# A change to a kernel

A Trainium2 kernel in Tile. Each change is traced through the code before it is run; then its result is given, and at the end why.

## The inputs

From the reference program:

~~~python
kernel_name = 'mk_prb_d1_jaxref_r4_5d60d1'
~~~

The reference program's inputs, by name, type and shape:

~~~text
L0_attn_x: float32 [2, 4096, 512]
L0_attn_W_to_kv: float32 [128, 512]
L0_attn_W_compress: float32 [64, 128]
L0_attn_ln_gamma: float32 [64]
L0_attn_ln_beta: float32 [64]
L0_attn_W_q_comp: float32 [64, 64]
L0_attn_W_kv_comp: float32 [128, 64]
L0_attn_W_comp2lat: float32 [128, 64]
L0_attn_W_out_res: float32 [512, 128]
L0_attn_b_out_res: float32 [512]
L0_ffn_router_w: float32 [16, 512]
L0_ffn_gate_w: float32 [16, 512, 256]
L0_ffn_up_w: float32 [16, 512, 256]
L0_ffn_down_w: float32 [16, 256, 512]
L0_ffn_shared_gate_w: float32 [512, 512]
L0_ffn_shared_up_w: float32 [512, 512]
L0_ffn_shared_down_w: float32 [512, 512]
~~~

## The kernel

This version passes the check below.

~~~python
from contextlib import ExitStack
import concourse.bass as bass
import concourse.tile as tile
from concourse import mybir
from concourse.masks import make_identity
from concourse._compat import with_exitstack
F32 = mybir.dt.float32
I32 = mybir.dt.int32
U32 = mybir.dt.uint32
AF = mybir.ActivationFunctionType
ALU = mybir.AluOpType
AX = mybir.AxisListType
DRAM = bass.MemoryType.DRAM
PSUM = bass.MemoryType.PSUM
SP = mybir.EngineType.SP
ORDERED = {mybir.EngineType.PE, mybir.EngineType.DVE, mybir.EngineType.Activation}
P = 128
NB, T, D = 2, 4096, 512
NTOK = NB * T
NT = NTOK // P
NG = NTOK // 512
GPB = T // 512
NPR = T // 256
NPA = 7
DC = 64
NE, FE, FS = 16, 256, 512
TOPK = 2
EPS = 1e-5
NEG = -1e30
SCALE = 1.0 / 8.0
SB = 256
NPF = -(-(NTOK * TOPK - NE * (SB - 1)) // SB)
NBLK = (NTOK * TOPK + NE * (P - 1)) // P
NSG = NBLK - 2 * NPF
NU = NPF + NSG
NSLOT = NBLK * P
NTAIL = 6
WBUFS = 3
GBUFS = 6
@with_exitstack
def tile_mla_then_moe(
    ctx: ExitStack,
    tc: tile.TileContext,
    x: bass.AP,
    W_to_kv: bass.AP,
    W_compress: bass.AP,
    ln_gamma: bass.AP,
    ln_beta: bass.AP,
    W_q_comp: bass.AP,
    W_kv_comp: bass.AP,
    W_comp2lat: bass.AP,
    W_out_res: bass.AP,
    b_out_res: bass.AP,
    router_w: bass.AP,
    gate_w: bass.AP,
    up_w: bass.AP,
    down_w: bass.AP,
    shared_gate_w: bass.AP,
    shared_up_w: bass.AP,
    shared_down_w: bass.AP,
    rope: bass.AP,
    out: bass.AP,
):
    nc = tc.nc
    mm, tr = nc.tensor.matmul, nc.tensor.transpose
    V, S, G = nc.vector, nc.scalar, nc.gpsimd
    dram = ctx.enter_context(tc.tile_pool(name="dram", bufs=1, space=DRAM))
    xn_d = dram.tile([NTOK, D + TOPK], F32, name="xn_d")
    acc_d = dram.tile([NTOK, D], F32, name="acc_d")
    y_d = dram.tile([NSLOT, D], F32, name="y_d")
    order_d = [dram.tile([NE * NTOK, 1], F32, name=f"order_d{t}") for t in range(4)]
    ps = ctx.enter_context(tc.tile_pool(name="ps", bufs=2, space=PSUM))
    def psA(name):
        return ps.tile([P, 2, 512], F32, tag="A", name=name)
    def psB(name):
        return ps.tile([P, 512], F32, tag="B", name=name)
    def psO(name, second=False):
        return ps.tile([P, 512], F32, tag="T" if second else "O", name=name, bufs=1)
    keep = ctx.enter_context(tc.tile_pool(name="keep", bufs=1))
    def kept(shape, dtype, name):
        return keep.tile(shape, dtype, tag=name, name=name)
    ident = kept([P, P], F32, "ident")
    make_identity(nc, ident)
    eps_t = kept([P, 1], F32, "eps_t")
    G.memset(eps_t, EPS)
    mask = kept([P, 512], F32, "mask")
    G.memset(mask, 0.0)
    G.affine_select(out=mask[:, 384:512], in_=mask[:, 384:512], compare_op=ALU.is_ge, fill=NEG,
                    base=0, pattern=[[-1, P]], channel_multiplier=1)
    qT = [kept([P, 512], F32, f"qT{h}") for h in range(GPB)]
    kT = [kept([P, 512], F32, f"kT{h}") for h in range(GPB)]
    vv = [kept([P, NB, 4, DC], F32, f"vv{h}") for h in range(GPB)]
    WO = kept([P, D], F32, "WO")
    rl = kept([P, NB, 2 * NPR], F32, "rl")
    pos_all = kept([P, TOPK, NT], U32, "pos_all")
    pos = [pos_all[:, k] for k in range(TOPK)]
    table = kept([P, NBLK], U32, "table")
    choice = kept([P, NBLK], F32, "choice")
    eb = kept([1, NU], I32, "eb")
    used = kept([1, 1], I32, "used")
    iot = kept([P, NBLK], F32, "iot")
    G.iota(iot, pattern=[[1, NBLK]], base=0, channel_multiplier=0, allow_small_or_imprecise_dtypes=True)
    at = ctx.enter_context(tc.tile_pool(name="at", bufs=2))
    tb = ctx.enter_context(tc.tile_pool(name="rt", bufs=1))
    ones = tb.tile([P, P], F32, name="ones")
    G.memset(ones, 1.0)
    tri = tb.tile([P, P], F32, name="tri")
    G.memset(tri, 1.0)
    G.affine_select(out=tri, in_=tri, compare_op=ALU.is_gt, fill=0.0, base=0,
                    pattern=[[1, P]], channel_multiplier=-1)
    oh = [tb.tile([P, NT, NE], F32, name=f"oh{k}") for k in range(TOPK)]
    ranks = tb.tile([P, TOPK, NT], F32, name="ranks")
    rank = [ranks[:, k] for k in range(TOPK)]
    run = tb.tile([P, NE], F32, name="run0")
    G.memset(run, 0.0)
    tok = tb.tile([P, NT, TOPK], F32, name="tok")
    pid = tb.tile([P, 1], F32, name="pid")
    G.iota(pid, pattern=[[1, 1]], base=0, channel_multiplier=1, allow_small_or_imprecise_dtypes=True)
    G.iota(tok, pattern=[[TOPK * P, NT], [1, TOPK]], base=0, channel_multiplier=TOPK, allow_small_or_imprecise_dtypes=True)
    ft2 = tb.tile([P, 1], F32, name="ft2")
    code = tb.tile([P, NE], F32, name="code")
    sums = [tb.tile([P, 2, NE], F32, name=f"sums{u}") for u in range(2)]
    codes = tb.tile([P, TOPK, NT], F32, name="codes")
    def offsets():
        cnt_i = tb.tile([P, NE], I32, name="cnt_i")
        V.tensor_copy(cnt_i, run)
        V.tensor_scalar(cnt_i, cnt_i, SB.bit_length() - 1, None, ALU.logical_shift_right)
        fr = tb.tile([P, 2, NE], F32, name="fr")
        V.tensor_copy(fr[:, 0, :], cnt_i)
        rem = tb.tile([P, NE], F32, name="rem")
        V.scalar_tensor_tensor(rem, fr[:, 0, :], -float(SB), run, ALU.mult, ALU.add)
        V.tensor_scalar(cnt_i, rem, float(P - 1), None, ALU.add)
        V.tensor_scalar(cnt_i, cnt_i, P.bit_length() - 1, None, ALU.logical_shift_right)
        V.tensor_copy(fr[:, 1, :], cnt_i)
        ca, cb = sums
        V.tensor_copy(ca, fr)
        s = 1
        while s < NE:
            V.tensor_copy(cb[:, :, 0:s], ca[:, :, 0:s])
            V.tensor_tensor(cb[:, :, s:], ca[:, :, s:], ca[:, :, 0:NE - s], ALU.add)
            ca, cb = cb, ca
            s *= 2
        V.tensor_scalar(ft2, ca[:, 0, NE - 1:NE], 2.0, None, ALU.mult)
        V.tensor_tensor(exc, ca, fr, ALU.subtract)
        V.scalar_tensor_tensor(code, fr[:, 0, :], 128.0, exc[:, 0, :], ALU.mult, ALU.add)
        V.scalar_tensor_tensor(off, fr[:, 0, :], -2.0, exc[:, 1, :], ALU.mult, ALU.add)
        V.tensor_scalar(off, off, ft2, None, ALU.add)
        V.scalar_tensor_tensor(code, code, 256.0, off, ALU.mult, ALU.add)
        sums[:] = [ca, cb]
    def offsets_of_tokens():
        for k in range(TOPK):
            (V if k == 0 else G).tensor_tensor(oh[k], oh[k], code.unsqueeze(1).to_broadcast([P, NT, NE]), ALU.mult)
        for k in range(TOPK):
            V.tensor_reduce(codes[:, k, :], oh[k], AX.X, ALU.add)
    def slots():
        ci = tb.tile([P, TOPK, NT], U32, name="ci")
        V.tensor_copy(ci, codes)
        part = tb.tile([P, TOPK, NT], U32, name="part")
        field = []
        for shift, bits in ((15, 7), (8, 7), (0, 8)):
            V.tensor_scalar(part, ci, shift, (1 << bits) - 1, ALU.logical_shift_right, ALU.bitwise_and)
            f_k = tb.tile([P, TOPK, NT], F32, name=f"field{shift}")
            V.tensor_copy(f_k, part)
            field.append(f_k)
        fF, fA, fB = field
        V.scalar_tensor_tensor(fF, fF, float(SB), ranks, ALU.mult, ALU.is_le)
        V.scalar_tensor_tensor(fB, fA, -2.0, fB, ALU.mult, ALU.add)
        V.tensor_tensor(fB, fB, fF, ALU.mult)
        V.scalar_tensor_tensor(fA, fA, float(SB), ranks, ALU.mult, ALU.add)
        V.scalar_tensor_tensor(fA, fB, float(P), fA, ALU.mult, ALU.add)
        V.tensor_copy(pos_all, fA)
    def blocks():
        ends = tb.tile([P, 2, NE], F32, name="ends_b")
        V.tensor_scalar(ends[:, 0], sums[0][:, 0, :], 2.0, None, ALU.mult)
        V.tensor_scalar(ends[:, 1], sums[0][:, 1, :], ft2, None, ALU.add)
        base = tb.tile([P, 2 * NE], F32, name="base_b")
        e64 = tb.tile([P, NE], F32, name="e64")
        V.tensor_scalar(e64, iot[:, 0:NE], float(NTOK // P), None, ALU.mult)
        V.scalar_tensor_tensor(base[:, 0:NE], exc[:, 0, :], -2.0, e64, ALU.mult, ALU.add)
        V.tensor_tensor(base[:, NE:], e64, off, ALU.subtract)
        step = tb.tile([P, 2 * NE - 1], F32, name="step_b")
        V.tensor_tensor(step, base[:, 1:], base[:, 0:2 * NE - 1], ALU.subtract)
        row_f = tb.tile([P, 2], F32, name="row_f")
        is_in = tb.tile([P, 2, 2 * NE - 1], F32, name="is_in")
        n_b = tb.tile([P, 2], F32, name="n_b")
        for u in range(2):
            V.tensor_scalar(n_b[:, u:u + 1], pid, float(u * P), None, ALU.add)
            V.scalar_tensor_tensor(is_in[:, u], ends.rearrange("p u e -> p (u e)")[:, 0:2 * NE - 1], n_b[:, u:u + 1], step,
                                   ALU.is_le, ALU.mult)
        V.tensor_reduce(row_f, is_in, AX.X, ALU.add)
        V.tensor_tensor(row_f, row_f, n_b, ALU.add)
        V.tensor_scalar(row_f, row_f, base[:, 0:1], float(NE * NTOK // P - 1), ALU.add, ALU.min)
        V.tensor_copy(row, row_f)
    row = tb.tile([P, 2], U32, name="row")
    exc = tb.tile([P, 2, NE], F32, name="exc")
    off = tb.tile([P, NE], F32, name="off")
    def experts_of_units():
        fb = tb.tile([P, 1], F32, name="fb")
        V.tensor_scalar(fb, pid, float(NPF), None, ALU.add)
        V.scalar_tensor_tensor(fb, pid, 2.0, fb, ALU.mult, ALU.min)
        ends = tb.tile([P, 2 * NE], F32, name="ends")
        V.tensor_scalar(ends[:, 0:NE], sums[0][:, 0, :], 2.0, None, ALU.mult)
        V.tensor_scalar(ends[:, NE:], sums[0][:, 1, :], ft2, None, ALU.add)
        V.tensor_scalar(ends, ends, fb, None, ALU.is_le)
        eu = tb.tile([P, 1], F32, name="eu")
        V.tensor_reduce(eu, ends, AX.X, ALU.add)
        over = tb.tile([P, 1], F32, name="over")
        V.tensor_tensor(over, fb, ft2, ALU.is_ge)
        V.scalar_tensor_tensor(eu, over, -float(NE), eu, ALU.mult, ALU.add)
        V.tensor_scalar(eu, eu, float(NE - 1), None, ALU.min)
        return eu
    def experts_to_row(eu):
        pt = psB("pt_eu")
        tr(pt[0:1, 0:P], eu, ident)
        V.tensor_tensor(used, sums[0][0:1, 1, NE - 1:NE], ft2[0:1, :], ALU.add)
        V.tensor_copy(eb, pt[0:1, 0:NU])
    def quarter(t, i, j):
        return t[:, 2 * i:2 * i + 2, j * 256:(j + 1) * 256]
    def held(eng, A, s):
        A11, A21, A12, A22 = quarter(A, 0, 0), quarter(A, 0, 1), quarter(A, 1, 0), quarter(A, 1, 1)
        eng.tensor_tensor(s[:, 1], A11, A21, ALU.subtract)
        eng.tensor_tensor(A21, A21, A22, ALU.add)
        eng.tensor_tensor(s[:, 0], A21, A11, ALU.subtract)
        eng.tensor_tensor(s[:, 2], A12, s[:, 0], ALU.subtract)
    def moved(eng, B, t):
        B11, B12, B21, B22 = quarter(B, 0, 0), quarter(B, 0, 1), quarter(B, 1, 0), quarter(B, 1, 1)
        eng.tensor_tensor(t[:, 1], B22, B12, ALU.subtract)
        eng.tensor_tensor(t[:, 0], t[:, 1], B11, ALU.add)
        eng.tensor_tensor(t[:, 2], t[:, 0], B21, ALU.subtract)
        eng.tensor_tensor(B12, B12, B11, ALU.subtract)
    def factors(A, s, B, t):
        return {1: (quarter(A, 0, 0), quarter(B, 0, 0)), 2: (quarter(A, 1, 0), quarter(B, 1, 0)),
                3: (s[:, 2], quarter(B, 1, 1)), 4: (quarter(A, 1, 1), t[:, 2]),
                5: (quarter(A, 0, 1), quarter(B, 0, 1)), 6: (s[:, 0], t[:, 0]), 7: (s[:, 1], t[:, 1])}
    def product(pieces, n):
        for o, fac in pieces:
            lhs, rhs = fac[n]
            for r in range(2):
                for c in range(2):
                    mm(out=o[:, r, :], lhsT=lhs[:, c, r * P:(r + 1) * P], rhs=rhs[:, c, :],
                       start=c == 0, stop=c == 1)
    with tc.tile_pool(name="p1w", bufs=1) as pw:
        gam = pw.tile([P, 1], F32, name="gam")
        bet = pw.tile([P, 1], F32, name="bet")
        RC = pw.tile([P, 4, NE + DC], F32, name="RC")
        Wqk = pw.tile([P, P], F32, name="Wqk")
        Wqk_r = pw.tile([P, P], F32, name="Wqk_r")
        WvT = pw.tile([P, DC], F32, name="WvT")
        b_bc = pw.tile([P, D], F32, name="b_bc")
        Wg = pw.tile([P, 4, FS], F32, name="Wg")
        Wu = pw.tile([P, 4, FS], F32, name="Wu")
        Wd = pw.tile([P, 4, D], F32, name="Wd")
        Wg_s, Wu_s, Wd_s = (pw.tile([P, 3, 2, 256], F32, name=f"W{k}_s") for k in "gud")
        with tc.tile_pool(name="p1", bufs=2) as p1:
            def kept_sum(k, name):
                return p1.tile([P, 2, 512], F32, tag=f"k{k}", name=name, bufs=1)
            def load_x(g):
                t = p1.tile([P, 4, D], F32, tag="x", name=f"x{g}")
                nc.sync.dma_start(
                    out=t, in_=x[g * 512:(g + 1) * 512, :].rearrange("(i p) d -> p i d", p=P)
                )
                return t
            def rstd_of(mv, n, name):
                r = p1.tile([P, n], F32, tag="rstd", name=name, bufs=4)
                S.activation(r, mv[:, :, 1], AF.Sqrt, bias=eps_t)
                V.reciprocal(r, r)
                return r
            def front(g, xt):
                st = p1.tile([P, 4, 6], F32, tag="st", name=f"st{g}")
                mv = p1.tile([P, 4, 2], F32, tag="mv", name=f"mv{g}")
                for i in range(4):
                    V.bn_stats(st[:, i, :], xt[:, i, :])
                    V.bn_aggr(mv[:, i, :], st[:, i, :])
                r = rstd_of(mv, 4, f"rx{g}")
                xn = p1.tile([P, 4, D + TOPK], F32, tag="xn", name=f"xn{g}", bufs=1)
                for i in range(4):
                    V.tensor_scalar(xn[:, i, 0:D], xt[:, i, :], mv[:, i, 0:1], r[:, i:i + 1],
                                    ALU.subtract, ALU.mult)
                G.tensor_tensor(xt, xt, b_bc.unsqueeze(1).to_broadcast([P, 4, D]), ALU.add)
                return (xn,)
            ranked = []
            def rank_of(g, idx8):
                nonlocal run
                j = slice(g * 4, g * 4 + 4)
                idf = p1.tile([P, 4, TOPK], F32, tag="idf", name=f"idf{g}")
                V.tensor_copy(idf, idx8[:, :, 0:TOPK])
                for k in range(TOPK):
                    V.tensor_tensor(oh[k][:, j, :], iot[:, 0:NE].unsqueeze(1).to_broadcast([P, 4, NE]),
                                    idf[:, :, k:k + 1].to_broadcast([P, 4, NE]), ALU.is_equal)
                both = p1.tile([P, 4, NE], F32, tag="both", name=f"both{g}")
                G.tensor_tensor(both, oh[0][:, j, :], oh[1][:, j, :], ALU.add)
                pt = psB(f"prk{g}")
                for u, W in enumerate((tri, ones)):
                    mm(out=pt[:, u * 64:(u + 1) * 64], lhsT=W, rhs=both.rearrange("p i e -> p (i e)"),
                       start=True, stop=True)
                sl = p1.tile([P, 4, NE], F32, tag="sl", name=f"sl{g}")
                for i in range(4):
                    V.tensor_tensor(sl[:, i, :], pt[:, i * NE:(i + 1) * NE], run, ALU.add)
                    nxt = tb.tile([P, NE], F32, tag="run", name=f"run{g}_{i}", bufs=3)
                    V.tensor_tensor(nxt, pt[:, 64 + i * NE:64 + (i + 1) * NE], run, ALU.add)
                    run = nxt
                for k in range(TOPK):
                    t = p1.tile([P, 4, NE], F32, tag="rkt", name=f"rkt{g}_{k}")
                    G.tensor_tensor(t, oh[k][:, j, :], sl, ALU.mult)
                    V.tensor_reduce(rank[k][:, j], t, AX.X, ALU.add)
                at_f = p1.tile([P, 4, TOPK], F32, tag="at_f", name=f"at_f{g}")
                V.scalar_tensor_tensor(at_f, idf, float(NTOK), ranks[:, :, j].rearrange("p k i -> p i k"),
                                       ALU.mult, ALU.add)
                at_u = p1.tile([P, 4, TOPK], U32, tag="at_u", name=f"at_u{g}")
                V.tensor_copy(at_u, at_f)
                def scatter():
                    for n in range(4 * TOPK):
                        i, k = n // TOPK, n % TOPK
                        G.indirect_dma_start(
                            out=order_d[n % 4], out_offset=bass.IndirectOffsetOnAxis(ap=at_u[:, i, k:k + 1], axis=0),
                            in_=tok[:, g * 4 + i, k:k + 1], in_offset=None)
                ranked.append(scatter)
            def group(g, xt, xn, cn, ahead):
                xnT = p1.tile([P, 4, 512], F32, tag="xnT", name=f"xnT{g}", bufs=1)
                for c in range(4):
                    pt = psB(f"pt{g}_{c}")
                    for i in range(4):
                        tr(pt[:, i * P:(i + 1) * P], xn[:, i, c * P:(c + 1) * P], ident)
                    (V.tensor_copy if c == 3 else S.copy)(xnT[:, c, :], pt)
                plc = psO(f"plc{g}")
                lc = plc.rearrange("p (i f) -> p i f", f=P)
                for i in range(4):
                    for c in range(4):
                        mm(out=lc[:, i, 0:NE + DC], lhsT=xnT[:, c, i * P:(i + 1) * P], rhs=RC[:, c, :],
                           start=(c == 0), stop=(c == 3))
                lg = p1.tile([P, 4, NE], F32, tag="lg", name=f"lg{g}")
                V.tensor_copy(lg, lc[:, :, 0:NE])
                st = p1.tile([P, 4, 6], F32, tag="st", name=f"stc{g}")
                mv = p1.tile([P, 4, 2], F32, tag="mv", name=f"mvc{g}")
                for i in range(4):
                    V.bn_stats(st[:, i, :], lc[:, i, NE:NE + DC])
                    V.bn_aggr(mv[:, i, :], st[:, i, :])
                r = rstd_of(mv, 4, f"rc{g}")
                b = g // GPB
                for i in range(4):
                    V.tensor_scalar(cn[:, i, b, :], lc[:, i, NE:NE + DC], mv[:, i, 0:1], r[:, i:i + 1],
                                    ALU.subtract, ALU.mult)
                top8 = p1.tile([P, 4, 8], F32, tag="top8", name=f"top8{g}")
                idx8 = p1.tile([P, 4, 8], U32, tag="idx8", name=f"idx8{g}")
                for i in range(4):
                    V.max(out=top8[:, i, :], in_=lg[:, i, :])
                    V.max_index(out=idx8[:, i, :], in_max=top8[:, i, :], in_values=lg[:, i, :])
                dl = p1.tile([P, 4, 1], F32, tag="dl", name=f"dl{g}")
                V.tensor_tensor(dl, top8[:, :, 1:2], top8[:, :, 0:1], ALU.subtract)
                S.activation(dl, dl, AF.Exp)
                ww = p1.tile([P, 4, 1], F32, tag="ww", name=f"ww{g}")
                V.tensor_scalar(ww, dl, 1.0, None, ALU.add)
                V.reciprocal(ww, ww)
                V.tensor_copy(xn[:, :, D:D + 1], ww)
                V.tensor_tensor(xn[:, :, D + 1:D + 2], dl, ww, ALU.mult)
                nxt = ahead()
                nc.sync.dma_start(
                    out=xn_d[g * 512:(g + 1) * 512, :].rearrange("(i p) d -> p i d", p=P), in_=xn
                )
                if nxt is None:
                    rank_of(g, idx8)
                    ranked.pop()()
                    project(g - GPB, cn)
                xs = p1.tile([P, 3, 2, 256], F32, tag="xs", name=f"xs{g}", bufs=1)
                if g == seq[0]:
                    other_weights()
                    no_choices()
                moved(V, xnT, xs)
                hT = p1.tile([P, 4, 512], F32, tag="hT", name=f"hT{g}", bufs=1)
                fac = [factors(W, s, xnT, xs) for W, s in ((Wg, Wg_s), (Wu, Wu_s))]
                def two(name):
                    t = psA(f"{name}{g}")
                    return t, [(t[:, u].rearrange("p (r t) -> p r t", r=2), fac[u]) for u in range(2)]
                def gated(t, i, j):
                    S.activation(t[:, 0], t[:, 0], AF.Silu)
                    V.tensor_tensor(quarter(hT, i, j), t[:, 0].rearrange("p (r t) -> p r t", r=2),
                                    t[:, 1].rearrange("p (r t) -> p r t", r=2), ALU.mult)
                k1, k2, k3 = (kept_sum(k, f"gs{k}_{g}") for k in range(3))
                def sent(n):
                    b, o = two(f"gu{n}_")
                    product(o, n)
                    return b
                S.copy(k1, sent(1))
                V.tensor_tensor(k2, k1, sent(6), ALU.add)
                V.tensor_tensor(k1, k1, sent(2), ALU.add)
                gated(k1, 0, 0)
                V.tensor_tensor(k3, k2, sent(7), ALU.add)
                b5 = sent(5)
                V.tensor_tensor(k2, k2, b5, ALU.add)
                k1 = kept_sum(0, f"gs3_{g}")
                V.tensor_tensor(k1, k3, b5, ALU.add)
                gated(k1, 1, 1)
                V.tensor_tensor(k3, k3, sent(4), ALU.subtract)
                gated(k3, 1, 0)
                b3 = sent(3)
                hs = p1.tile([P, 3, 2, 256], F32, tag="xs", name=f"hs{g}", bufs=1)
                V.tensor_tensor(hs[:, 0], quarter(hT, 1, 1), quarter(hT, 0, 0), ALU.subtract)
                V.tensor_tensor(k2, k2, b3, ALU.add)
                gated(k2, 0, 1)
                if nxt is not None:
                    rank_of(g, idx8)
                else:
                    offsets()
                    blocks()
                    experts_to_row(experts_of_units())
                if g == seq[2]:
                    zero = pw.tile([P, D], F32, name="zero")
                    G.memset(zero, 0.0)
                    for n in range(NBLK - NTAIL, NBLK):
                        nc.sync.dma_start(out=y_d[n * P:(n + 1) * P, :], in_=zero)
                if g == seq[0]:
                    moved(V, Wd, Wd_s)
                h11, h21, h12, h22 = (quarter(hT, i, j) for i in range(2) for j in range(2))
                V.tensor_tensor(hs[:, 0], hs[:, 0], h21, ALU.add)
                V.tensor_tensor(hs[:, 1], h11, h21, ALU.subtract)
                V.tensor_tensor(h21, h21, h22, ALU.add)
                V.tensor_tensor(hs[:, 2], h12, hs[:, 0], ALU.subtract)
                fac_d = factors(hT, hs, Wd, Wd_s)
                banks = {1: lambda n: psO(n, True), 2: psO, 4: lambda n: psA(n)[:, 0], 6: lambda n: psO(n, True),
                         7: lambda n: psA(n)[:, 0], 5: psO, 3: lambda n: psO(n, True)}
                def summed(n):
                    t = banks[n](f"pd{n}_{g}").rearrange("p (r d) -> p r d", r=2)
                    product([(t, fac_d)], n)
                    return t
                def onto_x(i, j, t):
                    xq = quarter(xt, i, j)
                    V.tensor_tensor(xq, xq, t, ALU.add)
                m1, m2, m3 = (kept_sum(k, f"ds{k}_{g}")[:, 0].rearrange("p (r d) -> p r d", r=2) for k in range(3))
                S.copy(m1, summed(1))
                onto_x(0, 0, summed(2))
                c4 = summed(4)
                V.tensor_tensor(quarter(xt, 1, 0), quarter(xt, 1, 0), c4, ALU.subtract)
                V.tensor_tensor(m2, m1, summed(6), ALU.add)
                onto_x(0, 0, m1)
                V.tensor_tensor(m3, m2, summed(7), ALU.add)
                c5 = summed(5)
                V.tensor_tensor(m2, m2, c5, ALU.add)
                onto_x(1, 1, c5)
                onto_x(1, 1, m3)
                onto_x(1, 0, m3)
                onto_x(0, 1, summed(3))
                onto_x(0, 1, m2)
                nc.sync.dma_start(
                    out=acc_d[g * 512:(g + 1) * 512, :].rearrange("(i p) d -> p i d", p=P), in_=xt
                )
                return nxt
            def project(h, cn):
                cs = p1.tile([P, 2, 512], F32, tag="cs", name=f"cs{h}", bufs=1)
                nc.sync.dma_start(out=cs, in_=rope[:, :, h * 512:(h + 1) * 512])
                ch = []
                for s in range(2):
                    pt = psB(f"ptc{h}_{s}")
                    src = cn
                    if s == 1:
                        src = p1.tile([P, 4, NB, DC], F32, tag="ro", name=f"cns{h}", bufs=1)
                        for b in range(NB):
                            S.copy(src[:, :, 1 - b, :], cn[:, :, b, :])
                    for i in range(4):
                        tr(pt[:, i * P:(i + 1) * P], src[:, i].rearrange("p b d -> p (b d)"), ident)
                    c = p1.tile([P, 512], F32, tag=f"chT{s}", name=f"chT{h}_{s}", bufs=1)
                    if s == 0:
                        V.tensor_scalar(c, pt, gam, bet, ALU.mult, ALU.add)
                    else:
                        S.activation(c, pt, AF.Identity, scale=gam, bias=bet)
                    ch.append(c)
                chT = ch[0]
                for w, dst in ((0, qT[h]), (DC, kT[h])):
                    qk = psA(f"qk{h}_{w}")
                    for u, W in enumerate((Wqk, Wqk_r)):
                        for b in range(NB):
                            o, e = slice(b * DC, (b + 1) * DC), slice((b ^ u) * DC, ((b ^ u) + 1) * DC)
                            mm(out=qk[o, u, :], lhsT=W[e, w:w + DC], rhs=ch[u][e, :], start=True, stop=True)
                    ro = p1.tile([P, 2, 512], F32, tag="ro", name=f"ro{h}_{w}", bufs=1)
                    V.tensor_tensor(ro, qk, cs, ALU.mult)
                    G.tensor_tensor(dst, ro[:, 0, :], ro[:, 1, :], ALU.add)
                pv = psA(f"pv{h}")
                for i in range(4):
                    for b in range(NB):
                        e = slice(b * DC, (b + 1) * DC)
                        mm(out=pv[:, b, i * DC:(i + 1) * DC], lhsT=chT[e, i * P:(i + 1) * P],
                           rhs=WvT[e, :], start=True, stop=True)
                S.copy(vv[h].rearrange("p b i d -> p b (i d)"), pv[:, :, 0:4 * DC])
            seq = [b * GPB + h for h in range(GPB) for b in range(NB)]
            x_first = load_x(seq[0])
            ka, kb, kc = (kept_sum(k, f"pro{k}") for k in range(3))
            wtk, wsum = ka[:, 0], ka[:, 1]
            wor, rw = kb[:, 0].rearrange("p (c l) -> p c l", c=4), kb[0:NE, 1]
            kc = kc.rearrange("p u f -> p (u f)")
            kc_z = p1.tile([P, NE * NTOK // P], F32, tag="ro", name="zeros", bufs=1)
            wcm, wcmT = kc[0:DC, 0:P], kc[:, P:P + DC]
            wqk = kc[:, 2 * P:3 * P].rearrange("p (u d) -> p u d", u=2)
            wcl = kc[:, 3 * P:4 * P].rearrange("p (u d) -> p u d", u=2)
            wv = kc[0:DC, 4 * P:5 * P].rearrange("p (u d) -> p u d", u=2)
            S.dma_start(out=rw, in_=router_w)
            S.dma_start(out=wtk, in_=W_to_kv)
            S.dma_start(out=wcm, in_=W_compress)
            nc.sync.dma_start(out=Wg, in_=shared_gate_w.rearrange("(c p) f -> p c f", p=P))
            nc.sync.dma_start(out=Wu, in_=shared_up_w.rearrange("(c p) f -> p c f", p=P))
            nc.sync.dma_start(out=Wd, in_=shared_down_w.rearrange("(c p) f -> p c f", p=P))
            nc.sync.dma_start(out=wor, in_=W_out_res.rearrange("(c p) l -> p c l", p=P))
            nc.sync.dma_start(out=b_bc, in_=b_out_res.partition_broadcast(P))
            for u in range(2):
                nc.sync.dma_start(out=wqk[0:DC, u, :], in_=W_q_comp)
                nc.sync.dma_start(out=wqk[DC:P, u, :], in_=W_kv_comp[0:DC, :])
                nc.sync.dma_start(out=wv[:, u, :], in_=W_kv_comp[DC:P, :])
                nc.sync.dma_start(out=wcl[:, u, :], in_=W_comp2lat)
                nc.sync.dma_start(out=gam[u * DC:(u + 1) * DC, :], in_=ln_gamma.unsqueeze(1))
                nc.sync.dma_start(out=bet[u * DC:(u + 1) * DC, :], in_=ln_beta.unsqueeze(1))
            pt = psB("pt_rw")
            for c in range(4):
                tr(pt[:, c * NE:(c + 1) * NE], rw[:, c * P:(c + 1) * P], ident[:NE, :NE])
            V.tensor_copy(RC[:, :, 0:NE], pt[:, 0:4 * NE].rearrange("p (c e) -> p c e", e=NE))
            pt = psB("pt_wcm")
            tr(pt[:, 0:DC], wcm, ident[:DC, :DC])
            V.tensor_copy(wcmT, pt[:, 0:DC])
            pt = psB("pt_wc")
            for c in range(4):
                mm(out=pt[:, c * DC:(c + 1) * DC], lhsT=wtk[:, c * P:(c + 1) * P], rhs=wcmT,
                   start=True, stop=True)
            V.tensor_copy(RC[:, :, NE:], pt[:, 0:4 * DC].rearrange("p (c e) -> p c e", e=DC))
            def other_weights():
                held(V, Wg, Wg_s)
                held(V, Wu, Wu_s)
                pt = psB("pt_qk")
                tr(pt[:, 0:P], wqk.rearrange("p u d -> p (u d)"), ident)
                tr(pt[:, P:P + DC], wv.rearrange("p u d -> p (u d)"), ident[:DC, :DC])
                V.tensor_copy(Wqk, pt[:, 0:P])
                V.tensor_copy(WvT, pt[:, P:P + DC])
                for h in (0, DC):
                    V.tensor_scalar(Wqk_r[:, h:h + 32], Wqk[:, h + 32:h + 64], -1.0, None, ALU.mult)
                    V.tensor_copy(Wqk_r[:, h + 32:h + 64], Wqk[:, h:h + 32])
                pt = psB("pt_wor")
                for c in range(4):
                    tr(pt[:, c * P:(c + 1) * P], wor[:, c, :], ident)
                V.tensor_tensor(wsum, pt, wtk, ALU.add)
                pt = psB("pt_wo")
                mm(out=pt, lhsT=wcl.rearrange("p u d -> p (u d)"), rhs=wsum, start=True, stop=True)
                V.tensor_copy(WO, pt)
            def no_choices():
                V.memset(kc_z, 0.0)
                for t in range(4):
                    nc.sync.dma_start(out=order_d[t].rearrange("(p f) o -> p (f o)", p=P), in_=kc_z)
            cur = (x_first, *front(seq[0], x_first))
            cn = None
            for n, g in enumerate(seq):
                def ahead(n=n):
                    if n + 1 == len(seq):
                        return None
                    t = load_x(seq[n + 1])
                    return (t, *front(seq[n + 1], t))
                if g < GPB:
                    cn = p1.tile([P, 4, NB, DC], F32, tag="cn", name=f"cn{g}")
                cur = group(g, *cur, cn, ahead)
                if g >= GPB and g != seq[-1]:
                    project(g - GPB, cn)
                while ranked:
                    ranked.pop()()
    waiting = []
    def exps(n, upto=None):
        while waiting and (n > 0 or (upto is not None and min(waiting)[0] <= upto)):
            e = min(waiting)
            waiting.remove(e)
            e[2]()
            n -= 1
    def wait_for_turn(key, f):
        wait_for_turn.count += 1
        waiting.append((key, wait_for_turn.count, f))
    wait_for_turn.count = 0
    def bank_pair(name):
        t = psA(name)
        return t[:, 0, :], t[:, 1, :]
    turns = [0, 0]
    def bank_of_three(name):
        got = []
        for b in range(NB):
            k = turns[0] % 3
            got.append(psO(f"{name}_{b}", True) if k == 2 else psB(f"{name}_{b}"))
            turns[0] += 1
        return got
    def copies(p):
        turns[1] += 1
        return V.tensor_copy if turns[1] % (5 if p + 1 < NPR else 2) == 0 else S.copy
    def two_banks(name):
        return [psB(f"{name}_{u}") for u in range(2)]
    def score_steps(E_tile, p, banks=bank_pair):
        rows = ([], [])
        steps = []
        for i in range(2):
            qb = 2 * p + i
            n = (qb + 1) * P
            nch = (n + 511) // 512
            mx = at.tile([P, NB, 8], F32, tag="mx", name=f"mx{qb}", bufs=4)
            sm = at.tile([P, NB, 4], F32, tag="sm", name=f"sm{qb}", bufs=4)
            nb = at.tile([P, NB], F32, tag="nb", name=f"nb{qb}", bufs=4)
            def chunk(c, i=i, qb=qb, n=n, nch=nch, mx=mx, sm=sm, nb=nb):
                w = min(512, n - c * 512)
                if c % 2 == 0:
                    rows[i].append(E_tile(p, f"E{qb}_{c}"))
                E = rows[i][c // 2]
                sc = banks(f"s{qb}_{c}")
                q = qT[p // 2][:, (qb % 4) * P:(qb % 4 + 1) * P]
                for b in range(NB):
                    e = slice(b * DC, (b + 1) * DC)
                    mm(out=sc[b][:, 0:w], lhsT=q[e, :], rhs=kT[c][e, 0:w], start=True, stop=True)
                o = (c % 2) * 512
                for b in range(NB):
                    dst, m = E[:, b, o:o + w], mx[:, b, c:c + 1]
                    if c == nch - 1:
                        V.tensor_tensor_reduce(out=dst, in0=sc[b][:, 0:w], in1=mask[:, 512 - w:], scale=SCALE,
                                               scalar=NEG, op0=ALU.add, op1=ALU.max, accum_out=m)
                    else:
                        V.tensor_scalar(dst, sc[b][:, 0:w], SCALE, None, ALU.mult, ALU.max, accum_out=m)
                if c < nch - 1:
                    return
                V.tensor_reduce(nb, mx[:, :, 0:nch], AX.X, ALU.max, negate=True)
                def piece(c, b, last):
                    w = min(1024, n - c * 1024)
                    E = rows[i][c][:, b, 0:w]
                    S.activation(E, E, AF.Exp, bias=nb[:, b:b + 1], accum_out=sm[:, b, c:c + 1])
                    if last:
                        r = rl[:, :, qb]
                        V.tensor_reduce(r, sm[:, :, 0:len(rows[i])], AX.X, ALU.add)
                        V.reciprocal(r, r)
                for c in range(len(rows[i])):
                    for b in range(NB):
                        last = c == len(rows[i]) - 1 and b == NB - 1
                        wait_for_turn((p, c), lambda c=c, b=b, last=last: piece(c, b, last))
            for c in range(nch):
                steps.append(lambda c=c, chunk=chunk: chunk(c))
        return rows, steps
    H = P // 2
    def attention(E_tile, first, last, rows, extras, banks, copies, E_read=lambda t: None):
        late = []
        def turn(p, js, eT, n):
            pt = banks(f"et{p}_{js[0]}")
            for u, j in enumerate(js):
                for b in range(NB):
                    for i in range(1 if j == n - 1 else 0, 2):
                        o = u * 256 + (b * 2 + i) * H
                        for h in range(2):
                            e = slice(h * H, (h + 1) * H)
                            tr(pt[h][:, o:o + H],
                               rows[i][j // 8][e, b, (j % 8) * P:(j % 8 + 1) * P], ident[e, e])
            for h in range(2):
                copy = copies(p)
                dst = eT.rearrange("p u h b i q -> p (u h) (b i q)")
                if js[1] < n - 1:
                    copy(dst[:, h:h + 3:2, :], pt[h].rearrange("p (u c) -> p u c", u=2))
                else:
                    copy(dst[:, h, :], pt[h][:, 0:256])
                    copy(eT[:, 1, h, :, 1, :],
                         pt[h][:, 256:].rearrange("p (b i q) -> p b i q", b=NB, i=2)[:, :, 1, :])
        def products(p, oT, js, eT, n):
            for u, j in enumerate(js):
                for b in range(NB):
                    o, e = oT[b * DC:(b + 1) * DC, 0:256], eT[:, u, :, b]
                    if j == n - 1:
                        o, e = o.rearrange("d (h i q) -> d h i q", h=2, i=2)[:, :, 1], e[:, :, 1]
                    else:
                        e = e.rearrange("p h i q -> p h (i q)")
                    mm(out=o, lhsT=vv[j // 4][:, b, j % 4, :], rhs=e, start=(j == 0), stop=(j == n - 1))
            if js[-1] == n - 1:
                V.tensor_copy(
                    qT[p // 2][:, (p % 2) * 256:(p % 2 + 1) * 256].rearrange("d (i h q) -> d i h q", i=2, h=2),
                    oT[:, 0:256].rearrange("d (h i q) -> d i h q", h=2, i=2))
        for p in range(first, last):
            nxt, steps = score_steps(E_tile, p + 1, bank_pair) if p + 1 < last else (None, [])
            oT = psO(f"oT{p}")
            more = extras(p)
            n, M = 2 * p + 2, p + 1
            early = max(1, M - 2)
            pieces = sum(NB * -(-(n + 1 + i) // 8) for i in (0, 1)) if p + 1 < last else 0
            turn_of = 0.0
            for m in range(M):
                js = [2 * m, 2 * m + 1]
                exps(0, (p, min(js[1] + 2, n - 1) // 8))
                eT = at.tile([P, 2, 2, NB, 2, H], F32, tag="eT", name=f"eT{p}_{m}", bufs=2)
                turn(p, js, eT, n)
                for j in js:
                    if j % 8 == 7 or j == n - 1:
                        for i in range(2):
                            E_read(rows[i][j // 8])
                for f in more[len(more) * m // M:len(more) * (m + 1) // M]:
                    if f:
                        f()
                if m < early:
                    for f in steps[len(steps) * m // early:len(steps) * (m + 1) // early]:
                        f()
                turn_of = min(turn_of + pieces / M, 2.0)
                exps(int(turn_of), (p + 1, 0) if m == M - 1 else None)
                turn_of -= int(turn_of)
                if late:
                    late.pop()()
                late.append(lambda p=p, oT=oT, js=js, eT=eT, n=n: products(p, oT, js, eT, n))
            rows = nxt
        late.pop()()
    ring_k = ctx.enter_context(tc.tile_pool(name="rk", bufs=4))
    on_way = tc.tile_pool(name="wx", bufs=1)
    wx = on_way.__enter__()
    ring_a = tc.tile_pool(name="ra", bufs=4)
    ra_ = ring_a.__enter__()
    def E_of(pool, name):
        return pool.tile([P, NB, 1024], F32, tag="E", name=name)
    def E_first(p, name):
        return E_of(ring_k if p % 2 or p == 0 else ra_, name)
    in_block = []
    def pick_blocks():
        for t in range(4):
            for u, w in ((0, P), (1, NBLK - P)):
                b = ra_.tile([P, P], F32, tag=f"in{t}{u}", name=f"in_block{t}{u}", bufs=1)
                G.indirect_dma_start(
                    out=b[0:w, :], out_offset=None, in_=order_d[t].rearrange("(n p) o -> n (p o)", p=P),
                    in_offset=bass.IndirectOffsetOnAxis(ap=row[0:w, u:u + 1], axis=0))
                in_block.append((u, w, b))
    assert NPA % 2 == 1
    pick_blocks()
    in_order = tc.manual_schedule(engines=ORDERED)
    in_order.__enter__()
    rows, todo = score_steps(E_first, 0, bank_pair)
    for f in todo:
        f()
    exps(9)
    n_single = NSG - NTAIL
    single_steps = [[(NPF + n, 2 * NPF + n) for n in range(m, min(m + 2, n_single))]
                    for m in range(0, n_single, 2)]
    steps2 = []
    for n in range(NPF):
        steps2.append([(n, 2 * n), (n, 2 * n + 1)])
        due = len(single_steps) * (n + 1) // NPF - len(single_steps) * n // NPF
        steps2 += single_steps[len(steps2) - n - 1:][:due]
    units = list(dict.fromkeys(u for step in steps2 for u, _ in step))
    flow = [(NPF + n, 2 * NPF + n) for n in range(NSG - NTAIL, NSG)]
    tail = [flow[n:n + 2] for n in range(0, len(flow), 2)]
    n_usual = len(steps2)
    steps2 += tail
    weights = {}
    gathered = {}
    def fetch(u):
        e = nc.values_load(
            eb[0:1, u:u + 1], engines=[SP], min_val=0, max_val=NE - 1,
            skip_runtime_bounds_check_because="a count of at most 16 flags, held to 15 on the chip",
        )
        k = len(weights) % (WBUFS + 1)
        pool, bufs = (wx, WBUFS) if k < WBUFS else (ex, 1)
        wgu = pool.tile([P, 4, 2 * FE], F32, tag="wgu", name=f"wgu{u}", bufs=bufs)
        wdn = pool.tile([P, 2, D], F32, tag="wdn", name=f"wdn{u}", bufs=bufs)
        nc.sync.dma_start(
            out=wgu[:, :, 0:FE],
            in_=gate_w[bass.ds(e, 1), :, :].rearrange("e (c p) f -> p (e c) f", p=P))
        nc.sync.dma_start(
            out=wgu[:, :, FE:],
            in_=up_w[bass.ds(e, 1), :, :].rearrange("e (c p) f -> p (e c) f", p=P))
        nc.sync.dma_start(
            out=wdn,
            in_=down_w[bass.ds(e, 1), :, :].rearrange("e (c p) f -> p (e c) f", p=P))
        weights[u] = wgu, wdn
    def fetch_for(t, upto=NU):
        todo = ([u for u, _ in steps2[t]] if t < n_usual else []) if upto == NU else units[:upto]
        for u in todo:
            if u not in weights:
                fetch(u)
    def gather_for(t, late=False):
        for _, n in steps2[t] if t < n_usual or late else []:
            x_n = wx.tile([P, D + TOPK], F32, tag="xg", name=f"xg{n}", bufs=GBUFS)
            G.indirect_dma_start(
                out=x_n, out_offset=None, in_=xn_d,
                in_offset=bass.IndirectOffsetOnAxis(ap=table[:, n:n + 1], axis=0))
            gathered[n] = x_n
    def table_done(ptab):
        both = tb.tile([P, NBLK], U32, name="both")
        V.tensor_copy(both, ptab[:, 0:NBLK])
        V.tensor_scalar(table, both, 1, None, ALU.logical_shift_right)
        V.tensor_scalar(both, both, 1, None, ALU.bitwise_and)
        V.tensor_copy(choice, both)
    def turn_table():
        ptab = psO("ptab", second=True)
        for v in range(2):
            of_v = [b for u, _, b in in_block if u == v]
            w = (P, NBLK - P)[v]
            for t, b in enumerate(of_v):
                mm(out=ptab[:, v * P:v * P + w], lhsT=b[0:w, :], rhs=ident[0:w, 0:w], start=(t == 0), stop=(t == 3))
        return ptab
    def table_of():
        ptab = turn_table()
        table_done(ptab)
    filling = {0: [lambda: fetch_for(0, WBUFS)],
               2: [table_of, lambda: [gather_for(t) for t in range(GBUFS // 2)]],
               3: [offsets_of_tokens], 4: [slots]}
    def fill(p):
        return filling.get(p, [])
    attention(E_first, 0, NPA, rows, fill, bank_of_three, copies)
    ring_a.__exit__(None, None, None)
    with tc.tile_pool(name="ex", bufs=2) as ex:
        fetch_for(1)
        xts = {}
        acts = {}
        slot_w = {}
        def x_T(t):
            xt = ex.tile([P, 4, 2, P], F32, tag="xt", name=f"xt{t}")
            pt = [psB(f"pxt{t}_{h}").rearrange("p (c v s) -> p c v s", c=4, v=2) for h in range(2)]
            rows = [gathered.pop(n) for _, n in steps2[t]]
            for c in range(4):
                for v, x_n in enumerate(rows):
                    for h in range(2):
                        e = slice(h * H, (h + 1) * H)
                        tr(pt[h][:, c, v, :], x_n[e, c * P:(c + 1) * P], ident[e, e])
            w = len(rows)
            for h in range(2):
                V.tensor_copy(xt[:, :, 0:w, h * H:(h + 1) * H], pt[h][:, :, 0:w, :])
            for (_, n), x_n in zip(steps2[t], rows):
                w = ex.tile([P, 1], F32, tag="sw", name=f"sw{n}", bufs=10)
                V.tensor_tensor(w, x_n[:, D + 1:D + 2], x_n[:, D:D + 1], ALU.subtract)
                V.scalar_tensor_tensor(w, w, choice[:, n:n + 1], x_n[:, D:D + 1], ALU.mult, ALU.add)
                slot_w[n] = w
            xts[t] = xt
        def gate_up(t):
            xt = xts.pop(t)
            blocks = steps2[t]
            w = len(blocks) * P
            pg = psA(f"pg{t}").rearrange("p g (f s) -> p g f s", f=2)
            if blocks[0][0] == blocks[-1][0]:
                parts = [(blocks[0][0], slice(0, w), xt.rearrange("p c v t -> p c (v t)")[:, :, 0:w])]
            else:
                parts = [(u, slice(v * P, (v + 1) * P), xt[:, :, v, :]) for v, (u, _) in enumerate(blocks)]
            for u, at_s, x_u in parts:
                for g in range(2):
                    for f in range(2):
                        for c in range(4):
                            mm(out=pg[:, g, f, at_s], lhsT=weights[u][0][:, c, g * FE + f * P:g * FE + (f + 1) * P],
                               rhs=x_u[:, c, :], start=(c == 0), stop=(c == 3))
            sg = ex.tile([P, 2, 2 * P], F32, tag="sg", name=f"esg{t}")
            h = ex.tile([P, 2, 2 * P], F32, tag="h", name=f"eh{t}")
            S.activation(sg[:, :, 0:w], pg[:, 0, :, 0:w], AF.Silu)
            V.tensor_tensor(h[:, :, 0:w], sg[:, :, 0:w], pg[:, 1, :, 0:w], ALU.mult)
            acts[t] = h
        def down(t):
            hT = acts.pop(t)
            py = psA(f"py{t}")
            for v, (u, n) in enumerate(steps2[t]):
                for c in range(2):
                    mm(out=py[:, v, :], lhsT=hT[:, c, v * P:(v + 1) * P], rhs=weights[u][1][:, c, :],
                       start=(c == 0), stop=(c == 1))
            for v, (_, n) in enumerate(steps2[t]):
                y = ex.tile([P, D], F32, tag="y", name=f"y{n}", bufs=4)
                S.activation(y, py[:, v, :], AF.Copy, scale=slot_w.pop(n))
                S.dma_start(out=y_d[n * P:(n + 1) * P, :], in_=y)
        rows, todo = score_steps(E_first, NPA, two_banks)
        half = len(todo) // 2
        t0 = n_usual - 6 - len(todo)
        for t in range(2):
            x_T(t)
        for t in range(n_usual + 1):
            if t < n_usual:
                fetch_for(t + 2)
                if t:
                    gather_for(t - 1 + GBUFS // 2)
                gate_up(t)
            if t0 <= t < t0 + len(todo):
                todo[t - t0]()
            if t:
                down(t - 1)
            if t >= t0 + half:
                exps(1)
            if t + 2 < n_usual:
                x_T(t + 2)
        more_than_usual = nc.values_load(used[0:1, 0:1], min_val=0, max_val=NBLK,
                                         skip_runtime_bounds_check_because="a sum of block counts that cannot exceed NBLK")
        with tc.If(more_than_usual > NBLK - NTAIL):
            for t in range(n_usual, len(steps2)):
                for u, _ in steps2[t]:
                    fetch(u)
                gather_for(t, True)
                x_T(t)
                gate_up(t)
                down(t)
    on_way.__exit__(None, None, None)
    rb_ = ctx.enter_context(tc.tile_pool(name="rb", bufs=8))
    fin = ctx.enter_context(tc.tile_pool(name="fin", bufs=2))
    live = []
    def E_rest(p, name):
        pool = rb_ if sum(t[0] is rb_ for t in live) < 8 else ring_k
        t = E_of(pool, name)
        live.append((pool, t))
        return t
    def E_read(t):
        live[:] = [e for e in live if e[1] is not t]
    parts = {}
    def load_parts(p):
        if p >= NPR:
            return
        tiles = {}
        for i in range(2):
            for b in range(NB):
                j = b * (NT // NB) + 2 * p + i
                t = fin.tile([P, D], F32, tag="ac", name=f"fac{j}", bufs=12)
                nc.sync.dma_start(out=t, in_=acc_d[j * P:(j + 1) * P, :])
                y = t if i == 0 else fin.tile([P, D], F32, tag="yy", name=f"fyy{j}", bufs=4)
                tiles[i, b] = j, t, y
        for k in range(TOPK):
            for j, t, y in tiles.values():
                G.indirect_dma_start(
                    out=y, out_offset=None, in_=y_d,
                    in_offset=bass.IndirectOffsetOnAxis(ap=pos[k][:, j:j + 1], axis=0),
                    compute_op=ALU.bypass if y is not t and k == 0 else ALU.add)
        parts[p] = tiles
    def combine(p, i):
        if i == 0:
            load_parts(p + 2)
        qb = 2 * p + i
        po = psA(f"po{qb}")
        for b in range(NB):
            e = slice(b * DC, (b + 1) * DC)
            mm(out=po[:, b, :], lhsT=qT[p // 2][e, (qb % 4) * P:(qb % 4 + 1) * P], rhs=WO[e, :],
               start=True, stop=True)
        for b in range(NB):
            j, a, y = parts[p][i, b]
            V.scalar_tensor_tensor(a, po[:, b, :], rl[:, b, qb:qb + 1], a, ALU.mult, ALU.add)
            if y is not a:
                V.tensor_tensor(a, a, y, ALU.add)
            nc.sync.dma_start(out=out[j * P:(j + 1) * P, :], in_=a)
    due = {}
    for c in range(NPR - 1):
        for i in range(2):
            due[6 + 7 * c + 3 * i] = (c, i)
    ends = {p: (p + 1) * (p + 2) // 2 - NPA * (NPA + 1) // 2 for p in range(NPA, NPR)}
    assert all(7 * c + 6 >= ends.get(c, 0) for c in range(NPR - 1)) and max(due) < ends[NPR - 1]
    def sums_of(p):
        first = ends[p] - (p + 1)
        return [lambda x=x: combine(*due[x]) if x in due else None for x in range(first, ends[p])]
    live += [(ring_k, t) for r in rows for t in r]
    for p in range(2):
        load_parts(p)
    attention(E_rest, NPA, NPR, rows, sums_of, bank_of_three, copies, E_read)
    for i in range(2):
        combine(NPR - 1, i)
    in_order.__exit__(None, None, None)
_INS = [
    'L0_attn_x', 'L0_attn_W_to_kv', 'L0_attn_W_compress', 'L0_attn_ln_gamma', 'L0_attn_ln_beta',
    'L0_attn_W_q_comp', 'L0_attn_W_kv_comp', 'L0_attn_W_comp2lat', 'L0_attn_W_out_res',
    'L0_attn_b_out_res', 'L0_ffn_router_w', 'L0_ffn_gate_w', 'L0_ffn_up_w', 'L0_ffn_down_w',
    'L0_ffn_shared_gate_w', 'L0_ffn_shared_up_w', 'L0_ffn_shared_down_w',
]
def _rope():
    import numpy as np
    inv = (np.float32(1.0) / np.float32(10000.0) ** (np.arange(0, DC, 2, dtype=np.float32) / np.float32(DC))).astype(np.float32)
    f = np.arange(T, dtype=np.float32)[None, :] * inv[:, None]
    c, s = np.cos(f), np.sin(f)
    return np.ascontiguousarray(np.stack([np.tile(c, (4, 1)), np.tile(s, (4, 1))], axis=1).astype(np.float32))
def kernel(**inputs):
    import numpy as np
    import concourse.bacc as bacc
    from concourse.bass_utils import run_bass_kernel_spmd as run
    nc = bacc.Bacc("TRN2", target_bir_lowering=False, num_devices=1)
    given = {name: np.ascontiguousarray(inputs[name]) for name in _INS}
    shape = given['L0_attn_x'].shape
    given['L0_attn_x'] = given['L0_attn_x'].reshape(NTOK, D)
    given['rope'] = _rope()
    arrays, args = {}, []
    for name, a in given.items():
        arrays[f"in_{name}_dram"] = a
        args.append(nc.dram_tensor(f"in_{name}_dram", a.shape, mybir.dt.from_np(a.dtype), kind="ExternalInput").ap())
    args.append(nc.dram_tensor("out_0_dram", (NTOK, D), F32, kind="ExternalOutput").ap())
    with tile.TileContext(nc) as tc:
        tile_mla_then_moe(tc, *args)
    r = run(nc, [arrays], core_ids=[0])
    return r.results[0]["out_0_dram"].reshape(shape)
~~~

## The check

Each version is built for the chip and then run in the instruction-level simulator with its race detector on. The run must end, and the outputs must be finite and agree with the reference within bounds. A version can fail by a data race, a semaphore race, a deadlock, NaN or inf, wrong values, a read of memory that it has not written, or a refusal by the build. The simulator fills memory that was never written with NaN and refuses most reads of bytes that still belong to an earlier tile. Tile gives a tile its slot at its first write; tiles of one tag take their slots in the order in which the code first writes them, while other ready work may be reordered; a deadlock over slots is found when the kernel is built.

## Change 1, to the kernel above

~~~diff
--- before.py
+++ after.py
@@ -631,6 +631,7 @@
     H = P // 2
     def attention(E_tile, first, last, rows, extras, banks, copies, E_read=lambda t: None):
         late = []
+        count = [0]
         def turn(p, js, eT, n):
             pt = banks(f"et{p}_{js[0]}")
             for u, j in enumerate(js):
@@ -674,7 +675,7 @@
             for m in range(M):
                 js = [2 * m, 2 * m + 1]
                 exps(0, (p, min(js[1] + 2, n - 1) // 8))
-                eT = at.tile([P, 2, 2, NB, 2, H], F32, tag="eT", name=f"eT{p}_{m}", bufs=2)
+                eT = turned_E.tile([P, 2, 2, NB, 2, H], F32, tag="eT", name=f"eT{p}_{m}")
                 turn(p, js, eT, n)
                 for j in js:
                     if j % 8 == 7 or j == n - 1:
@@ -689,11 +690,16 @@
                 turn_of = min(turn_of + pieces / M, 2.0)
                 exps(int(turn_of), (p + 1, 0) if m == M - 1 else None)
                 turn_of -= int(turn_of)
-                if late:
-                    late.pop()()
                 late.append(lambda p=p, oT=oT, js=js, eT=eT, n=n: products(p, oT, js, eT, n))
+                count[0] += 1
+                if count[0] % 2 == 0 and count[0] > 2:
+                    for f in late[:2]:
+                        f()
+                    del late[:2]
             rows = nxt
-        late.pop()()
+        for f in late:
+            f()
+    turned_E = ctx.enter_context(tc.tile_pool(name="te", bufs=3))
     ring_k = ctx.enter_context(tc.tile_pool(name="rk", bufs=4))
     on_way = tc.tile_pool(name="wx", bufs=1)
     wx = on_way.__enter__()
@@ -892,7 +898,7 @@
         for i in range(2):
             for b in range(NB):
                 j = b * (NT // NB) + 2 * p + i
-                t = fin.tile([P, D], F32, tag="ac", name=f"fac{j}", bufs=12)
+                t = fin.tile([P, D], F32, tag="ac", name=f"fac{j}", bufs=10)
                 nc.sync.dma_start(out=t, in_=acc_d[j * P:(j + 1) * P, :])
                 y = t if i == 0 else fin.tile([P, D], F32, tag="yy", name=f"fyy{j}", bufs=4)
                 tiles[i, b] = j, t, y
~~~

### Trace

**Step 1. The diff, hunk by hunk.**
- `attention` gains `count = [0]`, a Python counter that is fresh for each call.
- `eT` moves from pool `at` (tag "eT", `bufs=2`) to `turned_E`; the shape is unchanged.
- The one-turn lag of `products` becomes a batch: after an even turn above 2, `late[:2]` runs and is deleted. The end of the call flushes the whole of `late`.
- New pool `te`, `bufs=3`, opened just before `ring_k`.
- Tag "ac" in `fin` goes from 12 to 10 buffers.

**Step 2. Name and space.** `turned_E` is bound before `attention` is first called, so the closure finds it. One `eT` is 2·2·2·2·64·4 = 4096 B per partition. In the last phase `te` adds 12288 B, `at` loses 8192 B, and "ac" loses 2·2048 = 4096 B, a net of 0. The last phase therefore needs what it needed before. In the phase with `wx` and `ex` the growth is 4 KiB. A rough sum there is keep 55, rt 15, at 1, te 12, rk 32, wx 48.3 and ex 36.3, about 200 KiB against the roughly 208 KiB that the Trainium skill's SBUF page gives as usable. No refusal follows from this sum.

**Step 3. "ac" with 10 buffers.** Each `load_parts` takes 4 "ac" tiles. At `combine(p, 0)` the tiles of p and p+1 hold 8, so the first two of p+2 fit and the last two need tiles (0,0) and (0,1) of p. Those are freed by the output DMAs of the same `combine(p, 0)`, later in the code on SP. Does SP block itself? `ORDERED` names PE, DVE and Activation only, so a ready output DMA may precede a load that has no slot. The work of `combine(p, 0)` uses only `parts[p]`, which is already loaded. The question closes on `ORDERED = {...}`.

**Step 4. Does `combine` now read `qT` too early?** The final copy of `oT` into `qT` can come up to three turns late. `combine(c, 0)` is due at turn 6+7c of the second call, while `ends` gives 8 for c=7, 77 for c=13 and 92 for c=14. The dues are 55, 97 and 104. The smallest margin is 12 turns, and the flush precedes `combine(NPR - 1, i)`. The order holds.

**Step 5. Life of the `eT` tiles.** Number the turns of the first call from 1.
- Turns 1, 2, 3 append only; `late` = [1,2,3].
- Turn 4 writes eT4, then runs products 1 and 2.
- Turn 5 writes eT5; turn 6 writes eT6, then runs products 3 and 4.
- Turn 8 writes eT8, then runs products 5 and 6.

At the write of eT8, tiles 5, 6 and 7 are live, filling all three slots. In general an even turn k writes a tile whose slot is freed only by products(k−3), which the code issues later in that same turn. Odd turns are clear: eT7 takes a slot freed by products in turn 6.

Is that already a cycle? The writes are copies on ACT or DVE, while the releases are matmuls on PE. PE can still move past the transposes, which write PSUM only. So the cycle exists only if PE, between transposes(k) and products(k−3), needs ACT or DVE work placed behind the blocked copy.

**Step 6. Turn 4 by hand (p=2, m=0).** Copies are counted by `turns[1]`, two per turn: turn k uses 2k−1 and 2k. Turn 4 uses 7 and 8, both not multiples of 5, so both are `S.copy`. ACT blocks; DVE does not. For p=2, `early` = 1, so all four chunks of p+1=3 run here through the two "A" buffers. DVE reads each one and frees it. `E` tiles for p=3 come from `ring_k`, whose p=0 tiles have already been read. PE reaches products 1, eT1 is freed, and ACT resumes. Turn 4 gets through. Turn 6 (copies 11 and 12) is on ACT too, and m=2 is not below `early`, so it has no chunks.

**Step 7. Turn 8 by hand (p=3, m=1).** Turns of p=3 are 7 to 10. The copy counts of turn 8 are 15 and 16. With p+1 < `NPR` the test is `turns[1] % 5 == 0`, so copy 15 (h=0) is `V.tensor_copy`. DVE now waits for an `eT` slot, that is, for products 5.

Chunks in this turn: M=4, `early` = max(1, 2) = 2. For p+1=4, qb=8 has n=1152 and `nch` 3; qb=9 has n=1280 and `nch` 3. Of these 6 steps, m=1 takes `steps[3:6]`, three chunks of qb=9.

Each chunk calls `bank_pair`, which makes one `psA` tile (tag "A", two buffers), read by `V.tensor_scalar` or `V.tensor_tensor_reduce`.
- The first chunk's matmuls take one "A" buffer; its earlier readers stand ahead of copy 15 on DVE.
- The second takes the other.
- The third needs the first chunk's buffer. Its readers are on DVE behind copy 15.

So PE waits at the third chunk for DVE; DVE waits at copy 15 for products 5; products 5 stands on PE behind the third chunk.

**Step 8. Can an order break the cycle?** The region runs under `tc.manual_schedule(engines=ORDERED)`, entered as `in_order`, which covers PE and DVE. Neither products 5 ahead of the third chunk nor the chunk's readers ahead of copy 15 is open to the scheduler. Copy 16 on ACT writes the same tile and needs the same slot, so taking it first does not help. The loop does not depend on data or timing.

**Step 9. Remaining places.** Turn 10 has no chunks, and the flush after turn 28 runs products 27 and 28 in order. `oT` has one buffer, but its copy is issued between products of successive p. Nothing there comes earlier than turn 8.

**Step 10. Weighing.** Space, `ac` and the `qT` order hold. The three-slot ring with a four-turn window survives turns 4 and 6 because ACT alone blocks there. At turn 8 a DVE copy and a third score chunk close a PE–DVE cycle on every schedule. The expected outcome is a deadlock over slots, found when the kernel is built.

Verdict before the run: it deadlocks (chance of passing: 5 in 100).

### Result

The version deadlocked.

~~~text
DeadlockException: Deadlock detected!
Tile xg98_6787 (needed by I-6790, InstDMACopy from kernel.py::771) is waiting for a slot of tag 'xg' of pool 'wx' (bufs=6); all of that tag's slots are held by xg0_5869, xg1_5873, xg2_5877, xg3_5881, xg4_5885, xg5_5889.
Tile eT3_1_5954 (needed by I-5973, InstTensorCopy from kernel.py::649) is waiting for a slot of tag 'eT' of pool 'te' (bufs=3); all of that tag's slots are held by eT2_1_5812, eT2_2_5850, eT3_0_5913.
Tile s9_2_5987 (needed by I-5988, InstMatmult from kernel.py::604) is waiting for a slot of tag 'A' of pool 'ps' (bufs=2); all of that tag's slots are held by s9_0_5976, s9_1_5981.
If the tiles on a line above must be live at the same time, raise bufs= for their tag or give some of them another tag.
  line 969, in kernel: with tile.TileContext(nc) as tc:
~~~

## Trying a fix

Step 7 found this: eT3_1 is its turn 8, barred by eT2_1, eT2_2 and eT3_0 (bufs=3), while s9_2 needs an "A" buffer behind s9_0 and s9_1. The late `late[:2]` batch sets it off; it must precede the chunks. The xg98 wait follows, as `x_T` is never reached.

~~~diff
--- before.py
+++ after.py
@@ -632,5 +632,4 @@
     def attention(E_tile, first, last, rows, extras, banks, copies, E_read=lambda t: None):
         late = []
-        count = [0]
         def turn(p, js, eT, n):
             pt = banks(f"et{p}_{js[0]}")
@@ -676,4 +675,8 @@
                 js = [2 * m, 2 * m + 1]
                 exps(0, (p, min(js[1] + 2, n - 1) // 8))
+                if len(late) > 2:
+                    for f in late[:2]:
+                        f()
+                    del late[:2]
                 eT = turned_E.tile([P, 2, 2, NB, 2, H], F32, tag="eT", name=f"eT{p}_{m}")
                 turn(p, js, eT, n)
@@ -692,9 +695,4 @@
                 turn_of -= int(turn_of)
                 late.append(lambda p=p, oT=oT, js=js, eT=eT, n=n: products(p, oT, js, eT, n))
-                count[0] += 1
-                if count[0] % 2 == 0 and count[0] > 2:
-                    for f in late[:2]:
-                        f()
-                    del late[:2]
             rows = nxt
         for f in late:
~~~

Before each even turn from 4 on, `late` holds three entries; the same pairs of products now run before the new tile is written, so three slots suffice and no copy waits for later PE work. The `oT` copy sits between the two products when a pair crosses p, behind only work already issued. Space is unchanged. The remaining risk is the 10-buffer "ac" tag, whose loads on unordered SP wait for later output DMAs. Chance of passing: 86 in 100.

The patched version passed the check.

The run confirms that three "eT" slots suffice with the pair ahead of the write, and no fault showed with 10 "ac" buffers; it was not run on a chip. The patch cures the fault. The pairs and their lag stay; it gives up transposes of an even turn ahead of that pair. "it must precede the chunks" is too strong: in turn 8 products 5 need only stand before the third chunk, where PE first waits for DVE, and a fourth "eT" slot would also break this cycle.

## Why change 1 failed

The rule comes from the code and the message: where the engines' order is fixed, a slot has to be freed by work that does not stand, on its own queue, behind anything that waits on the slot's next writer or on work queued behind that writer. Before the change, `if late:` and `late.pop()()` ran one product in each turn after the first, so the slot that a turn's `eT` tile took from `bufs=2` had been freed in the turn before.

On a chip. The build stops while the instructions are being ordered, so no program exists and nothing reaches a chip.

The trace in hindsight. The forecast of the deadlock was right. Steps 5, 7 and 8 decided it: the count of live tiles at turn 8, copy 15 on DVE with the third chunk out of "A" buffers, and the fixed order of both engines.

One figure is false. Step 2 has "wx 48.3": three `wgu` of 8192 B, three `wdn` of 4096 B and six `xg` of 2056 B give 49200 B, 48.05 KiB, or 48.19 KiB with `xg` padded to 2080 B. The total stays about 200 KiB, so nothing rested on it.

The patched version keeps the three "eT" slots, the 10 "ac" buffers and a lag of products, so space and "ac" hold for the checker, as steps 2 and 3 have it.

To carry over. When consumers are batched to run later in a fixed engine order, count the tiles live at each new tile's first write. Where no slot is free, check whether the releasing work stands on its queue behind something that needs that write or work queued behind it.
